# A change to a kernel

A Trainium2 kernel in raw Bass. Each change is traced through the code before it is run; then its result is given, and at the end why.

## The inputs

The reference program's inputs, by name, type and shape:

~~~text
x: float32 [8, 64, 512]
ctx_1024: float32 [8, 512, 512]
L0_xattn_Wg: float32 [512, 512]
L0_xattn_bg: float32 [512]
L0_xattn_Wo: float32 [512, 512]
L0_xattn_bo: float32 [512]
L0_attn_Wq: float32 [512, 512]
L0_attn_Wk: float32 [512, 512]
L0_attn_Wv: float32 [512, 512]
L0_attn_Wb: float32 [4, 512]
L0_attn_conv_q: float32 [512, 4]
L0_attn_conv_k: float32 [512, 4]
L0_attn_conv_v: float32 [512, 4]
L0_attn_fir_s: float32 [4, 128, 3]
L0_attn_fir_m: float32 [4, 128, 15]
L0_attn_fir_l: float32 [4, 128, 63]
L0_attn_gate_w: float32 [4, 5, 512]
L0_attn_gate_b: float32 [4, 5]
L0_attn_log_temp: float32 [4, 1]
L0_attn_eps_param: float32 [4, 1]
L0_attn_norm_w: float32 [128]
L0_attn_Wo: float32 [512, 512]
L0_ffn_gate_w: float32 [8, 512]
L0_ffn_gate_bias: float32 [8]
L0_ffn_w1: float32 [8, 512, 512]
L0_ffn_w3: float32 [8, 512, 512]
L0_ffn_w2: float32 [8, 512, 512]
L0_ffn_sw1: float32 [1024, 512]
L0_ffn_sw3: float32 [1024, 512]
L0_ffn_sw2: float32 [512, 1024]
~~~

## The kernel

This version passes the check below. Parts that the changes do not touch are left out, as marked.

~~~python
from contextlib import ExitStack
import numpy as np
import concourse.bass as bass
from concourse import mybir
P = 128
B, L, D = 8, 64, 512
TK = 512
H, DV = 4, 128
NT = B * L // P
PAIR = P // L
DC = D // P
NTOK = B * L
KS, KM, KL, KC = 3, 15, 63, 4
NE, NSH, FF = 8, 2, 512
NX = NE + NSH
FC = FF // P
# ... lines 17 to 23 stand in the diff
C_FIR = C_CONV + 3 * H * KC
C_NORM = C_FIR + H * (KS + KM)
C_GATE = C_NORM + 1
C_ROUT = C_GATE + DC * 24
NCOL = C_ROUT + DC * NE
R_BO = 0
R_GB = R_BO + D
R_TEMP = R_GB + H * NPROB
R_EPS = R_TEMP + H
R_RB = R_EPS + H
NROW = R_RB + NE
M_ID, M_INCL, M_BEFORE = 0, 1, 2
NMASK = 3
HF_ID, HF_STRICT, HF_L1 = 0, 1, 2
NLV = len(LEVELS)
NHALF = HF_L1 + 1 + len(LEVELS)
TOPK = 2
GB = 2
MINB = NTOK * TOPK // P
MAXB = MINB + NE - 1
PEEL = GB + 1
FIRST = MINB + 1 - PEEL
K_HALF = NMASK * P
K_THR = K_HALF + NHALF * L
K_NUM = K_THR + NTOK // P
NCONST = K_NUM + MAXB
F32 = mybir.dt.float32
# ... lines 51 to 55 left out
def perceiver_block(nc, x_in, ctx_in, ctxT_in, wg_in, wox_in, wqkv_in, wod_in, wffn_in, cols_in, rows_in,
                    masks_in, bg_in, zeros_in, firw_in, xs, ys, out):
    with ExitStack() as stack:
# ... lines 59 to 64 left out
        early = sb("early", [P, 3, 2048])
# ... lines 66 to 96 left out
        halves = consts[:, K_HALF:K_HALF + NHALF * L].rearrange("p (m n) -> p m n", n=L)
        bank = [stack.enter_context(nc.psum_tensor(f"bank{i}", [P, 512], F32)) for i in range(8)]
# ... lines 99 to 108 left out
        sq_b = early[:, 2, 1024:2048].rearrange("p (i n) -> p i n", i=2)
        flat = ring[:, :, :].rearrange("p t n -> p (t n)")
        wqkv = flat[:, 0:6144].rearrange("p (j c n) -> p j c n", j=3, c=DC)
        wod = flat[:, 6144:8192].rearrange("p (h n) -> p h n", h=H)
        vP, kP, qP, kbP, lt01, lt23, ttlt, att, tmmt, uP, bv = (
            flat[:, 8192 + 2048 * i:8192 + 2048 * (i + 1)].rearrange("p (h n) -> p h n", h=H) for i in range(11))
        def compact(block, i):
            return block.rearrange("p h n -> p (h n)")[:, 1024 * i:1024 * (i + 1)].rearrange("p (h n) -> p h n", h=H)
        lts = [compact(lt01, 0), compact(lt01, 1), compact(lt23, 0), compact(lt23, 1), compact(ttlt, 1)]
        tt, tm, mt = compact(ttlt, 0), compact(tmmt, 0), compact(tmmt, 1)
        def by_heads(v):
            return v[:, 0:NT * H].rearrange("p (t h) -> p t h", t=NT)
        def by_tile(v):
            return v.rearrange("p (t n) -> p t n", t=NT)
        def spread_half(which):
            return halves[:, which, :].unsqueeze(1).broadcast_to([P, NT, L])
        plane = [vP, kP, qP]
        sq2 = xnT[:, 0:2, :]
        yy = flat[:, 30720:31744].rearrange("p (h n) -> p h n", h=H)
        ct = spread_rows[0:24]
        sil = rows[:, R_BO:R_BO + D]
        raw1[0], raw3[0], raw2[0] = (early[:, i, :] for i in range(3))
        raws = [raw1, raw3, raw2]
        splits = [w1s, w3s, w2s]
# ... lines 133 to 139 stand in the diff
        def by_batch(v):
            return v.rearrange("p (b l) -> p b l", b=B)
        branch = [part[:, i] for i in range(3)]
        at = [0]
        def take(n):
            at[0] += n
            assert at[0] <= 1330
            return small[:, at[0] - n:at[0]]
        stats = take(NT * 6).rearrange("p (t n) -> p t n", t=NT)
        mv = take(NT * 2).rearrange("p (t n) -> p t n", t=NT)
        rs_in, rs_y, rs_a, rs_b = take(32), take(32), take(32), take(32)
        half = take(32)
        ones = take(2)
        mx, mc, nb, c0s, sm, rsm = (take(NT) for _ in range(6))
        lg = take(NT * 24).rearrange("p (t n) -> p t n", t=NT)
        gt = take(NT * 20).rearrange("p (t n) -> p t n", t=NT)
        gtm = take(NT * H)
        beta = take(NT * H).rearrange("p (t h) -> p t h", t=NT)
        itemp, epsc, epsm = take(H), take(H), take(H)
        ktr = take(32)
        cc = take(NT * 24).rearrange("p (t n) -> p t n", t=NT)
        orr = take(H * NT)
        rl = take(NT * NE).rearrange("p (t n) -> p t n", t=NT)
        prio = take(NE)
# ... lines 164 to 177 left out
        ld_ctxT = [sem(f"ld_ctxT{t}") for t in range(NT)]
        ld_ctx = [sem(f"ld_ctx{t}") for t in range(NT)]
        ld_bg = sem("ld_bg")
        ld_w1, ld_w3, ld_w2 = ([sem(f"ld_w{n}_{i}") for i in range(2)] for n in (1, 3, 2))
        ld_raw = [ld_w1, ld_w3, ld_w2]
        ld_xg = [sem(f"ld_xg{i}") for i in range(2)]
        st_y = [sem(f"st_y{i}") for i in range(2)]
        ld_yg = [sem(f"ld_yg{t}") for t in range(NT)]
        zeroed, placed = sem("zeroed"), sem("placed")
        w_hi = [sem(f"w_hi{i}") for i in range(3)]
        w_lo = [sem(f"w_lo{i}") for i in range(3)]
        ld_firw = [sem(f"ld_firw{h}") for h in range(H)]
        ld_stack = [sem(f"ld_stack{h}") for h in range(H)]
        stored = sem("stored")
        dve_step, act_step, pool_step = sem("dve_step"), sem("act_step"), sem("pool_step")
        names = ("pow_wanted", "pow_done", "pool_consts", "xn_ready", "xT_done", "xnT_ready", "y_done", "yT_ready",
                 "s_done", "bias_ready", "exp_done", "pT_done", "pT_ready",
                 "oT_done", "oT_ready", "proj_done", "x1_done", "gate_done", "gate_read", "gate_exp_wanted",
                 "gate_exp_done", "qkv_done", "lag0_done", "conv_done", "silu_done", "sq_done", "sumsq_done",
                 "vt_done", "bv_ready", "cc_ready", "ct_done", "ct_ready", "kq_done", "kq_ready", "kk_done",
                 "mt_ready", "at_done", "at_ready", "tt1_ready", "t1_done", "t1_ready", "lt_ready", "yl_done",
                 "yl_ready", "zz_done", "t_upd", "tt_upd", "u_done", "u_ready", "o_done",
                 "bc_done", "weighted", "summed", "o_ready", "osq_ready", "osum_done", "m_done", "x2_done", "rout_done",
                 "rout_read", "rexp_wanted", "rexp_done", "h1_done", "h3_done", "fsilu_done", "wod_scaled",
# ... lines 202 to 208 stand in the diff
            for_count[s.name] = for_count.get(s.name, 0) + 1
            ins.then_inc(s, 1)
            return for_count[s.name]
        def after(eng, ins, s):
            eng.wait_ge(s, signal(ins, s))
        def piece(which, r):
            return splits[which][r % 2][:, :, :].rearrange("p i (c n) -> p i c n", c=DC)
        def loaded(n, r):
            return 8 * (n - r % 2) + 16
        def expert_of(eng, j):
            return eng.value_load(expert_i[0:1, bass.ds(j, 1)], min_val=0, max_val=NE - 1)
        def first_of_last(eng):
            eng.wait_ge(S["expert_ready"], 1)
            return eng.value_load(expert_i[0:1, MAXB + GB - 1:], min_val=FIRST, max_val=MAXB - PEEL)
        block = stack.enter_context(nc.Block())
        @block.sync
        def _(sp):
            sp.dma_start(x[:, 0], x_in[0]).then_inc(ld_x[0], 16)
            sp.dma_start(consts[:], masks_in).then_inc(ld_masks, 16)
            for t in range(1, NT):
                sp.dma_start(x[:, t], x_in[t]).then_inc(ld_x[t], 16)
            sp.dma_start(wgT, wg_in).then_inc(ld_wg, 16)
            sp.dma_start(cols[:], cols_in).then_inc(ld_cols, 16)
            sp.dma_start(rows[:], rows_in).then_inc(ld_rows, 16)
            sp.dma_start(bgrow, bg_in).then_inc(ld_bg, 16)
            for t in range(NT):
                sp.dma_start(ring[:, t, 0:4096], ctxT_in[t]).then_inc(ld_ctxT[t], 16)
                sp.dma_start(ring[:, t, 4096:8192], ctx_in[t]).then_inc(ld_ctx[t], 16)
                if t == 0:
                    sp.dma_start(wox, wox_in).then_inc(ld_wox, 16)
            sp.wait_ge(S["oT_done"], 1)
            sp.dma_start(ring[:, 0, 0:6144], wqkv_in).then_inc(ld_wqkv, 16)
            sp.dma_start(ring[:, 0, 6144:8192], wod_in).then_inc(ld_wod, 16)
            def build_stack(h):
                sp.wait_ge(S["silu_done"], h + 1)
                if h == 0:
                    sp.wait_ge(S["proj_done"], NT)
                if h >= 2:
                    sp.wait_ge(S["fir_done"], h - 1)
                for j in range(STK):
                    for g in range(STK):
                        sp.dma_start(stack_f[h % 2][CG * j:CG * (j + 1), g, j:NTOK],
                                     vP[CG * g:CG * (g + 1), h, 0:NTOK - j]).then_inc(ld_stack[h], 16)
            def load_firw(h):
                if h < 2:
                    sp.wait_ge(S["qkv_done"], 3 * H)
                sp.dma_start(flat[:, FIRN * (h % 2):FIRN * (h % 2 + 1)], firw_in[h]).then_inc(ld_firw[h], 16)
            build_stack(0)
            build_stack(1)
            load_firw(0)
            load_firw(1)
            build_stack(2)
            load_firw(2)
# ... lines 262 to 267 stand in the diff
                             wffn_in[NE + e, :, 2048 * which:2048 * (which + 1)]).then_inc(ld_raw[which][e], 16)
            for e in range(NSH):
                load_shared(0, e)
                load_shared(1, e)
            load_shared(2, 0)
            sp.wait_ge(S["m_done"], NT * H)
            load_shared(2, 1)
            last_group = first_of_last(sp)
            def load_piece(j, r, which, expert):
                src = wffn_in[bass.ds(expert, 1), :, 2048 * which:2048 * (which + 1)].rearrange("o p n -> (o p) n")
                dst = raws[which][r % 2]
                sp.dma_start(dst[:, :] if r % 2 else dst, src).then_inc(ld_raw[which][r % 2], 16)
            def load_rows(j, r):
                if not isinstance(j, int) or j >= 2:
                    sp.wait_ge(S["xg_done"], j - 1)
                at = j * P
                sp.dma_start(xg[:, r % 2, :], xs[at:at + P] if isinstance(j, int) else xs[bass.ds(at, P)]).then_inc(
                    ld_xg[r % 2], 16)
            def load_up(j, r):
                expert = expert_of(sp, j)
                for which in range(2):
                    sp.wait_ge(w_lo[which], NSH + j - 1)
                    load_piece(j, r, which, expert)
                if isinstance(j, int) and j == 0:
                    sp.wait_ge(placed, 16 * TOPK * NT)
                load_rows(j, r)
            def load_down(j, r):
                expert = expert_of(sp, j)
                if isinstance(j, int) and j < NSH:
                    sp.wait_ge(S["sd_done"], NT)
                else:
                    sp.wait_ge(w_lo[2], j - 1)
# ... lines 300 to 304 left out
            with sp.Fori(0, last_group, GB) as done:
# ... lines 306 to 309 left out
            for t in range(NT):
                sp.wait_ge(S["acc_done"], t + 1)
                sp.dma_start(out[t], x[:, t]).then_inc(stored, 16)
            sp.wait_ge(stored, 16 * NT)
        @block.gpsimd
        def _(pool):
# ... lines 316 to 325 left out
            for pair in range(2):
                for l in range(NLV):
# ... lines 328 to 331 left out
            for h in range(H):
                pool.wait_ge(S["weighted"], 4 * h + 2)
                after(pool, pool.tensor_tensor(branch[0][:, h], branch[0][:, h], branch[1][:, h], ALU.add), pool_step)
                pool.wait_ge(S["weighted"], 4 * h + 4)
                after(pool, pool.tensor_tensor(branch[2][:, h], branch[2][:, h], vP[:, h], ALU.add), pool_step)
                pool.tensor_tensor(branch[0][:, h], branch[0][:, h], branch[2][:, h], ALU.add).then_inc(S["summed"], 1)
# ... lines 338 to 364 left out
        def _(pe):
# ... lines 366 to 387 left out
            def scores(t):
# ... lines 389 to 392 left out
                for c in range(DC):
                    for b in range(PAIR):
                        last = pe.matmul(bank[5 + t % 2][b * L:(b + 1) * L, :],
                                         yT[:, c, t * P + b * L:t * P + (b + 1) * L], ctxT[t][:, b, c, :],
                                         start=(c == 0), stop=(c == DC - 1))
                last.then_inc(S["s_done"], 1)
            def values(t):
# ... lines 400 to 409 left out
                else:
                    pe.wait_ge(S["o_kept"], t - 1)
                for k in range(TK // P):
                    for b in range(PAIR):
                        last = pe.matmul(bank[t % 2][b * L:(b + 1) * L, :],
                                         probsT_b[:, t % 2, k * P + b * L:k * P + (b + 1) * L], ctx[t][:, b, k, :],
                                         start=(k == 0), stop=(k == TK // P - 1))
                last.then_inc(S["pv_done"], 1)
            def turn_values(t):
                pe.wait_ge(S["o_kept"], t + 1)
# ... lines 420 to 445 left out
            pe.wait_ge(S["o_kept"], NT)
# ... lines 447 to 470 left out
                                     start=(c == 0), stop=(c == DC - 1))
                last.then_inc(S["qkv_done"], 1)
                if g == H:
                    gate_logits()
                if g >= H + 2:
                    sumsq(g - H - 2)
            for h in range(H):
                pe.wait_ge(S["silu_done"], h + 1)
                if h >= 2:
                    pe.wait_ge(S["bv_ready"], h - 1)
                for t in range(NT):
                    last = pe.transpose(bank[h % 2][:, t * P:(t + 1) * P], vP[:, h, t * P:(t + 1) * P], ident)
                last.then_inc(S["vt_done"], 1)
            sumsq(2 * H - 2)
            sumsq(2 * H - 1)
            def fir_rounds(h, lo, hi):
                for m in range(lo, hi):
                    if m == 0:
                        pe.wait_ge(S["stack_ready"], (STK - 1) * (h + 1))
                        pe.wait_ge(ld_firw[h], 16)
                        pe.wait_ge(S["fir_kept"], h)
                    for g in range(STK):
                        d = by_batch(bank[7][CG * g:CG * (g + 1), :])[:, :, STK * m:L]
                        v = stacked[h % 2][:, g, :, 0:L - STK * m]
# ... lines 495 to 500 stand in the diff
            for t in range(NT):
                last = pe.transpose(bank[3][0:24, t * P:(t + 1) * P], cc[:, t, :], ident)
            last.then_inc(S["ct_done"], 1)
            pe.wait_ge(S["ct_lo"], 1)
            def spread(dst, row):
                pick_row = ident_r[0:24, row:row + 1].broadcast_to([24, P])
                pe.wait_ge(S["identr_ready"], 1)
                pe.matmul(dst, pick_row, ct[:, 0, :], start=True, stop=False)
                return pe.matmul(dst, pick_row, ct[:, 1, :], start=False, stop=True)
            def coefficient(k, row):
                if k >= 2:
                    pe.wait_ge(S["kq_ready"], k - 1)
                spread(bank[5 + k % 2][:, :], row).then_inc(S["kq_done"], 1)
            for h in range(H):
                coefficient(h, H * NPROB + h)
            half_tiles = [(t, p) for t in range(NT) for p in range(PAIR)]
            def half_product(dst, left, right, width=L):
                for t, p in half_tiles:
                    s, d = slice(L * p, L * (p + 1)), slice(width * t, width * (t + 1))
                    last = pe.matmul(dst[s, d], left[s, L * t:L * (t + 1)], right(s, t), start=True, stop=True)
                return last
            def tile_of(v):
                return lambda s, t: v[s, L * t:L * (t + 1)]
            pe.wait_ge(S["bv_ready"], H)
            for h in range(H):
                pe.wait_ge(S["kq_ready"], h + 1)
                for t, p in half_tiles:
                    s = slice(t * P + L * p, t * P + L * (p + 1))
                    last = pe.matmul(bank[h][L * p:L * (p + 1), L * t:L * (t + 1)], kP[:, h, s], kbP[:, h, s],
# ... lines 530 to 533 left out
            fir_rounds(1, 0, FW // 2)
# ... lines 535 to 539 left out
            fir_rounds(1, FW // 2, FW)
            pe.wait_ge(S["kq_ready"], 2 * H)
            for h in range(H):
                if h == 3:
                    pe.wait_ge(S["at_ready"], 1)
# ... lines 545 to 548 left out
            def levels(pair, between):
                for l in range(NLV):
                    for hh in range(2):
                        h, n = 2 * pair + hh, 2 * (NLV * pair + l) + hh
# ... lines 553 to 555 left out
                        else:
                            pe.wait_ge(S["t_upd"], 2 * ((NLV - 1) * pair + l - 1) + hh + 1)
# ... lines 558 to 560 left out
                    for hh in range(2):
                        h, n = 2 * pair + hh, 2 * (NLV * pair + l) + hh
# ... lines 563 to 567 left out
                        last = half_product(bank[2 + hh][:, 0:NT * L], yy[:, h], tile_of(tt[:, h]))
                        if l < NLV - 1:
                            last = half_product(bank[2 + hh][:, NT * L:], tt[:, h], tile_of(yy[:, h]))
                        last.then_inc(S["zz_done"], 1)
                        between(2 * l + hh)
            def solved(h, b):
                pe.wait_ge(S["tt_upd"], 2 * (NLV * (h // 2 + 1) - 1) + h % 2 + 1)
                half_product(bank[b], tt[:, h], lambda s, t: bv[s, h, P * t:P * (t + 1)], P).then_inc(S["u_done"], 1)
            def attended(h, b):
                pe.wait_ge(S["u_ready"], h + 1)
                pe.wait_ge(S["at_ready"], H)
                for t in range(NT):
                    s = slice(t * P, (t + 1) * P)
                    last = pe.matmul(bank[b][:, s], uP[:, h, s], att[:, h, s], start=True, stop=True)
                last.then_inc(S["o_done"], 1)
            def square_sums(h, b):
                pe.wait_ge(S["osq_ready"], h + 1)
                for t in range(NT):
                    last = pe.matmul(bank[b][:, H * t + h:H * t + h + 1], sq2[:, h % 2, t * P:(t + 1) * P],
                                     ones[:, 0:1], start=True, stop=True)
                last.then_inc(S["osum_done"], 1)
            def weights_spread(step):
                for k in (2 * step, 2 * step + 1):
                    if k >= 2:
                        pe.wait_ge(S["weighted"], k - 1)
                    else:
# ... lines 594 to 600 stand in the diff
                        pe.wait_ge(S["u_ready"], 1)
                    solved(step, 6)
                if step == 2:
                    pe.wait_ge(S["fir_kept"], H)
                    attended(0, 7)
                if step == 4:
                    pe.wait_ge(S["o_ready"], 1)
                    attended(1, 7)
                if step == 6:
                    square_sums(0, 6)
                if step == 8:
                    square_sums(1, 6)
                if step < 8:
                    weights_spread(step)
            levels(0, between_first)
            levels(1, between_second)
            pe.wait_ge(S["weighted"], 4 * H)
            solved(2, 4)
            solved(3, 5)
            pe.wait_ge(S["o_ready"], 2)
            attended(2, 7)
            pe.wait_ge(S["pow_wanted"], 2 * NT + 2)
            attended(3, 6)
            pe.wait_ge(S["wod_scaled"], H)
            def out_projection(h, lo, hi):
                pe.wait_ge(S["o_ready"], h + 1)
                for t in range(lo, hi):
# ... lines 628 to 630 left out
                    pe.matmul(bank[n % 4][:, :], branch[0][:, h, t * P:(t + 1) * P], wod[:, h, :],
# ... lines 632 to 652 left out
            def products(dst, terms, first=True, final=True):
                for n, (lhsT, rhs) in enumerate(terms):
                    last = pe.matmul(dst, lhsT, rhs, start=(first and n == 0), stop=(final and n == len(terms) - 1))
# ... lines 656 to 733 left out
            def step(j, r, more=True):
# ... lines 735 to 744 left out
            for j in range(2):
                step(j, j)
            with pe.Fori(0, last_group, GB) as done:
                J = done + GB
                for r in (0, 1):
                    step(J + r, r)
            step(last_group + GB, 0, more=False)
# ... lines 752 to 754 left out
        def _(act):
            def store_xnT(layer, t):
# ... lines 757 to 761 left out
                act.activation(xnT[:, :, t * P:(t + 1) * P], bank[t % 2][:, :].rearrange("p (c n) -> p c n", c=DC),
                               ACT.Copy).then_inc(S["xnT_ready"], 1)
# ... lines 764 to 772 left out
            for t in range(NT):
# ... lines 774 to 776 left out
                if t >= 2:
                    act.wait_ge(S["pv_done"], t - 1)
                act.activation(probsT_b[:, t % 2, :], bank[7][:, :], ACT.Copy).then_inc(S["pT_ready"], 1)
                act.wait_ge(S["pv_done"], t + 1)
                act.wait_ge(S["rs_ready"], t + 1)
                if t >= 2:
                    act.wait_ge(S["oT_done"], t - 1)
                act.activation(o_b[:, t % 2, :], bank[t % 2][:, :], ACT.Copy,
                               scale=rsm[:, t:t + 1]).then_inc(S["o_kept"], 1)
# ... lines 786 to 796 left out
            def lag0(g):
                act.wait_ge(S["qkv_done"], g + 1)
                if g == 0:
                    act.wait_ge(S["oT_done"], NT)
                j, h = g // H, g % H
                w = C_CONV + (j * H + h) * KC + KC - 1
                act.activation(plane[j][:, h], bank[5 + g % 3][:, :], ACT.Copy,
                               scale=cols[:, w:w + 1]).then_inc(S["lag0_done"], 1)
            def silu(g):
                j, h = g // H, g % H
                act.wait_ge(S["conv_done"], g + 1)
                act.activation(plane[j][:, h], plane[j][:, h], ACT.Silu).then_inc(S["silu_done"], 1)
                if j > 0:
                    i = g - H
                    act.wait_ge(S["silu_done"], g + 1)
                    if i >= 2:
                        act.wait_ge(S["sumsq_done"], i - 1)
                    act.activation(sq_b[:, i % 2, :], plane[j][:, h], ACT.Square).then_inc(S["sq_done"], 1)
            lag0(0)
            for g in range(1, 3 * H):
                lag0(g)
                silu(g - 1)
                if g in (H + 2, H + 3):
                    gate_exp(g - H - 1)
            silu(3 * H - 1)
# ... lines 822 to 827 stand in the diff
            act.activation(ct[:, 0, :], bank[3][0:24, :], ACT.Copy).then_inc(S["ct_ready"], 1)
            keep_fir(1)
            for h in range(H):
                act.wait_ge(S["t1_done"], h + 1)
                act.activation(tm[:, h], bank[h][:, 0:NT * L], ACT.Copy).then_inc(S["t1_ready"], 1)
            def high(which, n, r):
                act.wait_ge(ld_raw[which][r % 2], loaded(n, r))
                raw = raws[which][r % 2]
                act.activation(splits[which][r % 2][:, 0, :], raw[:, :] if r % 2 else raw,
                               ACT.Copy).then_inc(w_hi[which], 1)
            def keep_solved(h, b):
                act.wait_ge(S["u_done"], h + 1)
                act.activation(uP[:, h], bank[b][:, :], ACT.Copy).then_inc(S["u_ready"], 1)
            def squares(h):
                act.wait_ge(S["o_ready"], h + 1)
                if h >= 2:
                    act.wait_ge(S["osum_done"], h - 1)
                act.activation(sq2[:, h % 2, :], branch[0][:, h], ACT.Square).then_inc(S["osq_ready"], 1)
            for pair in range(2):
                for l in range(NLV):
                    for hh in range(2):
                        h, n = 2 * pair + hh, 2 * (NLV * pair + l) + hh
                        act.wait_ge(S["yl_done"], n + 1)
                        if l >= 1:
                            act.wait_ge(S["zz_done"], n - 1)
# ... lines 853 to 858 stand in the diff
                    if pair == 1 and l == 2:
                        squares(0)
                        high(0, 0, 0)
                    if pair == 1 and l == 3:
# ... lines 863 to 868 stand in the diff
            squares(3)
            high(1, 0, 0)
            act.wait_ge(S["o_done"], H)
            high(0, 1, 1)
            high(1, 1, 1)
            act.wait_ge(S["m_done"], NT * H)
            for t in range(NT):
                act.wait_ge(S["xn_ready"], 2 * NT + t + 1)
                store_xnT(2, t)
                act.wait_ge(S["xnT_ready"], 2 * NT + t + 1)
                act.activation(xe[:, 0, :, t * P:(t + 1) * P], xnT[:, :, t * P:(t + 1) * P],
                               ACT.Copy).then_inc(S["xr_hi"], 1)
            act.wait_ge(S["rexp_wanted"], 1)
            act.activation(rl, rl, ACT.Exp).then_inc(S["rexp_done"], 1)
            def silu_of(n, b):
                act.wait_ge(S["h1_done"], n + 1)
                if not isinstance(n, int) or n >= 1:
                    act.wait_ge(S["prod_ready"], n)
                else:
                    act.wait_ge(S["xr_lo"], NT)
                act.activation(sil, bank[b][:, :], ACT.Silu).then_inc(S["fsilu_done"], 1)
            for n in range(NSH * FC):
                silu_of(n, 2 * (n % 2))
            def high_routed(j, r, which):
# ... lines 893 to 895 left out
            def high_down(j, r):
# ... lines 897 to 904 left out
                act.activation(w2s[r % 2][:, 0, :], raw[:, :] if r % 2 else raw, ACT.Copy).then_inc(w_hi[2], 1)
            def keep_rows(j, r):
# ... lines 907 to 909 left out
                act.activation(xgT[:, r % 2, 0, :], bank[6][:, :], ACT.Copy).then_inc(S["xg_hi"], 1)
            def turned(j, r):
# ... lines 912 to 914 left out
                act.activation(hTs[:, r % 2, 0, :], bank[2][:, :], ACT.Copy).then_inc(S["hT_hi"], 1)
            def keep_output(j, r):
# ... lines 917 to 919 left out
                act.activation(yout[:, r % 2, :], bank[3 + 4 * (r % 2)][:, :], ACT.Copy).then_inc(S["y_kept"], 1)
# ... lines 921 to 925 left out
            def step(j, r, more=True):
# ... lines 927 to 944 left out
            for j in range(2):
                step(j, j)
            with act.Fori(0, last_group, GB) as done:
                J = done + GB
                for r in (0, 1):
                    step(J + r, r)
            step(last_group + GB, 0, more=False)
# ... lines 952 to 956 left out
        def _(dve):
# ... lines 958 to 1010 left out
            def normalise(t):
                dve.wait_ge(S["exp_done"], t + 1)
                dve.reciprocal(rsm[:, t:t + 1], sm[:, t:t + 1]).then_inc(S["rs_ready"], 1)
# ... lines 1014 to 1043 left out
                do(dve.reciprocal(beta, beta))
                do(dve.tensor_tensor(gt, lg[:, :, 0:20], over_tokens(rows[:, R_GB:R_GB + 20], 20), ALU.add))
                for t in range(NT):
                    g3 = gt[:, t, :].rearrange("p (h n) -> p h n", h=H)
                    do(dve.tensor_tensor(g3, g3, itemp.unsqueeze(2).broadcast_to([P, H, NPROB]), ALU.mult))
                do(dve.tensor_reduce(gtm, gth, AX, ALU.max))
                after(dve, dve.tensor_tensor(gth, gth, spreadm, ALU.subtract), S["gate_exp_wanted"])
            def gating_3():
                dve.wait_ge(S["gate_exp_done"], 2)
                do(dve.tensor_reduce(gtm, gth, AX, ALU.add))
                do(dve.reciprocal(gtm, gtm))
                do(dve.tensor_tensor(gth, gth, spreadm, ALU.mult))
                do(dve.tensor_scalar(epsc, rows[:, R_EPS:R_EPS + H], 0.0, 0.2, ALU.max, ALU.min))
                do(dve.tensor_scalar(epsm, epsc, -float(NPROB), 1.0, ALU.mult, ALU.add))
                for t in range(NT):
                    g3 = gt[:, t, :].rearrange("p (h n) -> p h n", h=H)
                    do(dve.tensor_tensor(g3, g3, epsm.unsqueeze(2).broadcast_to([P, H, NPROB]), ALU.mult))
                    do(dve.tensor_tensor(g3, g3, epsc.unsqueeze(2).broadcast_to([P, H, NPROB]), ALU.add))
            for h in range(H):
                dve.wait_ge(ld_wod, 16)
                dve.tensor_scalar(wod[:, h, :], wod[:, h, :], cols[:, C_NORM:C_NORM + 1], None,
                                  ALU.mult).then_inc(S["wod_scaled"], 1)
            def lagged(dst, src, w, lag):
                d, s = by_batch(dst)[:, :, lag:L], by_batch(src)[:, :, 0:L - lag]
                return dve.scalar_tensor_tensor(out=d, in0=s, scalar=w, in1=d, op0=ALU.mult, op1=ALU.add)
# ... lines 1069 to 1081 stand in the diff
                    ins.then_inc(S["fir_taps"], 1)
            def clear_heads(h):
                dve.wait_ge(ld_stack[h], 16 * STK * STK)
                for j in range(1, STK):
                    heads = stack_f[h % 2][CG * j:CG * (j + 1)].rearrange("p g (b l) -> p (g b) l", b=B)
                    dve.memset(heads[:, :, 0:j], 0.0).then_inc(S["stack_ready"], 1)
            for g in range(3 * H):
                j, h = g // H, g % H
                dve.wait_ge(S["lag0_done"], g + 1)
                for lag in range(1, KC):
                    w = C_CONV + (j * H + h) * KC + KC - 1 - lag
                    ins = lagged(plane[j][:, h], bank[5 + g % 3][:, :], cols[:, w:w + 1], lag)
                    if lag < KC - 1:
                        do(ins)
                    else:
                        ins.then_inc(S["conv_done"], 1)
                if g >= H:
                    fir_taps(2 * (g - H), 2 * (g - H) + 2)
                if g == 2 * H + 2:
                    clear_heads(0)
                if g == H + 1:
                    gating_1()
                if g == H + 2:
                    gating_2()
# ... lines 1106 to 1125 left out
            for h in range(H):
                if h == 0:
                    dve.wait_ge(S["ct_ready"], 1)
                    dve.tensor_tensor(ct[:, 1, :], bank[3][0:24, :], ct[:, 0, :].bitcast(F32),
                                      ALU.subtract).then_inc(S["ct_lo"], 1)
                dve.wait_ge(S["kq_done"], h + 1)
                dve.tensor_tensor(kbP[:, h], kP[:, h], bank[5 + h % 2][:, :], ALU.mult).then_inc(S["kq_ready"], 1)
            for h in range(H):
                dve.wait_ge(S["kk_done"], h + 1)
                for t in range(NT):
                    s = slice(t * L, (t + 1) * L)
                    ins = dve.scalar_tensor_tensor(out=mt[:, h, s], in0=bank[h][:, s],
                                                   scalar=ktr[:, NT * h + t:NT * h + t + 1],
                                                   in1=halves[:, HF_STRICT, :], op0=ALU.mult, op1=ALU.mult)
                after(dve, ins, S["mt_ready"])
                t3 = by_tile(tt[:, h])
                do(dve.tensor_tensor(t3, by_tile(mt[:, h]), spread_half(HF_L1), ALU.mult))
                dve.tensor_tensor(t3, spread_half(HF_ID), t3, ALU.subtract).then_inc(S["tt1_ready"], 1)
            for h in range(H):
                dve.wait_ge(S["kq_done"], H + h + 1)
                dve.tensor_tensor(qP[:, h], qP[:, h], bank[5 + h % 2][:, :], ALU.mult).then_inc(S["kq_ready"], 1)
            fir_taps(4 * H, 6 * H)
            for h in range(H):
                dve.wait_ge(S["at_done"], h + 1)
                for t in range(NT):
                    s = slice(t * P, (t + 1) * P)
                    ins = dve.scalar_tensor_tensor(out=att[:, h, s], in0=bank[4 + h % 3][:, s],
                                                   scalar=ktr[:, NT * h + t:NT * h + t + 1],
                                                   in1=masks[:, M_INCL, :], op0=ALU.mult, op1=ALU.mult)
                    if t < NT - 1:
                        do(ins)
                    else:
                        ins.then_inc(S["at_ready"], 1)
            def update(pair, l, hh):
                h, n = 2 * pair + hh, 2 * (NLV * pair + l) + hh
                dve.wait_ge(S["zz_done"], n + 1)
# ... lines 1162 to 1178 stand in the diff
                    dve.tensor_tensor(dst, dst, bank[4 + k % 2][:, :], ALU.mult).then_inc(S["weighted"], 1)
            def add_attended(h, b):
                dve.wait_ge(S["summed"], h + 1)
                dve.wait_ge(S["o_done"], h + 1)
                dve.tensor_tensor(branch[0][:, h], branch[0][:, h], bank[b][:, :], ALU.add).then_inc(S["o_ready"], 1)
            def mean_square(lo, hi, b):
                dve.wait_ge(S["osum_done"], hi)
                v = by_heads(rs_in)[:, :, lo:hi]
                after(dve, dve.tensor_scalar(v, by_heads(bank[b])[:, :, lo:hi], 1.0 / DV, 1e-5, ALU.mult, ALU.add),
                      S["pow_wanted"])
            for n in range(2 * NLV):
                update(1, n // 2, n % 2)
                if n in (3, 5):
                    add_attended(n // 2 - 1, 7)
                if n < 2 * H:
                    weigh(n)
            mean_square(0, 2, 6)
            def low(which, n, r):
                dve.wait_ge(w_hi[which], n + 1)
                split, raw = splits[which][r % 2], raws[which][r % 2]
                dve.tensor_tensor(split[:, 1, :], raw[:, :] if r % 2 else raw, split[:, 0, :].bitcast(F32),
                                  ALU.subtract).then_inc(w_lo[which], 1)
            def head_rsqrt(lo, hi):
                a, b, v, y, o = (by_heads(r)[:, :, lo:hi] for r in (rs_a, rs_b, rs_in, rs_y, orr))
# ... lines 1203 to 1327 left out
            def step(j, r, more=True):
# ... lines 1329 to 1346 left out
            for j in range(2):
                step(j, j)
            with dve.Fori(0, last_group, GB) as done:
                J = done + GB
                for r in (0, 1):
                    step(J + r, r)
            step(last_group + GB, 0, more=False)
            turned(last_group + GB, 0)
            dve.wait_ge(S["x3_done"], NT)
            for t in range(NT):
                dve.wait_ge(ld_yg[t], 16 * TOPK)
                for k in range(TOPK):
                    ins = dve.scalar_tensor_tensor(out=x[:, t, :], in0=yg(k * NT + t), scalar=gates[:, k, t:t + 1],
                                                   in1=x[:, t, :], op0=ALU.mult, op1=ALU.add)
                    if k == 0:
                        do(ins)
                    else:
                        ins.then_inc(S["acc_done"], 1)
def kernel(**inputs):
    import concourse.bacc as bacc
    from concourse.bass_utils import run_bass_kernel_spmd
    a = {k: np.asarray(v) for k, v in inputs.items()}
    def chunks(w):
        return w.reshape(-1, P, w.shape[1]).transpose(1, 0, 2).reshape(P, -1)
    ctx = a["ctx_1024"]
# ... lines 1372 to 1382 stand in the diff
                           chunks(wgate), chunks(a["L0_ffn_gate_w"].T)], axis=1)
    row = np.concatenate([a["L0_xattn_bo"], a["L0_attn_gate_b"].ravel(), a["L0_attn_log_temp"].ravel(),
                          a["L0_attn_eps_param"].ravel(), a["L0_ffn_gate_bias"]])
    w1 = list(a["L0_ffn_w1"]) + list(a["L0_ffn_sw1"].reshape(NSH, FF, D))
    w3 = list(a["L0_ffn_w3"]) + list(a["L0_ffn_sw3"].reshape(NSH, FF, D))
    w2 = list(a["L0_ffn_w2"]) + list(a["L0_ffn_sw2"].reshape(D, NSH, FF).transpose(1, 0, 2))
    i, j = np.meshgrid(np.arange(P), np.arange(P), indexing="ij")
    same = i // L == j // L
    merge = [(i // (2 * m) == j // (2 * m)) & (i // m % 2 == 0) & (j // m % 2 == 1) for m in (1,) + LEVELS]
    masks = np.stack([i == j, same & (i <= j), i < j], axis=1).reshape(P, -1)
    halves = np.stack([m[:L, :L] for m in [i == j, same & (i < j)] + merge], axis=1).reshape(L, -1)
    masks = np.concatenate([masks, np.concatenate([halves] * PAIR), np.broadcast_to(P * np.arange(NT), (P, NT)),
                            np.broadcast_to(np.arange(MAXB), (P, MAXB))], axis=1).astype(np.float32)
    arrays = {
        "x_in": a["x"].reshape(NT, P, D),
        "ctx_in": by_tile,
        "ctxT_in": byT,
        "wg_in": chunks(a["L0_xattn_Wg"].T).reshape(P, DC, D),
        "wox_in": chunks(a["L0_xattn_Wo"]).reshape(P, DC, D),
        "wqkv_in": np.concatenate([chunks(a[f"L0_attn_W{s}"].T) for s in "vkq"], axis=1),
        "wod_in": chunks(a["L0_attn_Wo"].T),
        "wffn_in": np.stack([np.concatenate([chunks(p.T), chunks(q.T), chunks(r.T)], axis=1)
                             for p, q, r in zip(w1, w3, w2)]),
        "cols_in": cols,
        "rows_in": np.broadcast_to(row, (P, NROW)),
        "masks_in": masks,
        "bg_in": np.broadcast_to(a["L0_xattn_bg"], (P, D)),
        "zeros_in": np.zeros((MAXB * P, D), np.float32),
        "firw_in": firw.reshape(H, P, FIRN),
    }
    arrays = {k: np.ascontiguousarray(v) for k, v in arrays.items()}
# ... lines 1414 to 1419 left out
    return r.results[0]["out"].reshape(B, L, D)
~~~

## The check

Each version is built for the chip and then run in the instruction-level simulator with its race detector on. The run must end, and the outputs must be finite and agree with the reference within bounds. A version can fail by a data race, a semaphore race, a deadlock, NaN or inf, wrong values, a read of memory that it has not written, or a refusal by the build. The simulator fills memory that was never written with NaN and refuses most reads of bytes that still belong to an earlier tile.

## Change 1, to the kernel above

~~~diff
--- before.py
+++ after.py
@@ -17,7 +17,10 @@
 STK = 4
 FW = -(-KL // STK)
 CG = P // STK
-FIRN = STK * FW * CG
+FM = -(-KM // STK)
+FIRN = STK * (FW + FM) * CG
+VH = 2
+TAPS = KS * H + KM * VH
 LEVELS = (2, 4, 8, 16, 32)
 NPROB = 5
 C_CONV = 0
@@ -133,7 +136,7 @@
         hraw = hTe[0][:, 0:2, :]
         def yg(i):
             return hTe[i // FC][:, i % FC, :]
-        firw = [flat[:, FIRN * i:FIRN * (i + 1)].rearrange("p (g m n) -> p g m n", g=STK, m=FW) for i in range(2)]
+        firw = [flat[:, FIRN * i:FIRN * (i + 1)].rearrange("p (g m n) -> p g m n", g=STK, m=FW + FM) for i in range(2)]
         eflat = early[:, :, :].rearrange("p i n -> p (i n)")
         stack_f = [eflat[:, 2048 * i:2048 * (i + 1)].rearrange("p (g n) -> p g n", g=STK) for i in range(2)]
         stacked = [v.rearrange("p g (b l) -> p g b l", b=B) for v in stack_f]
@@ -202,7 +205,7 @@
                  "xr_hi", "xr_lo", "sel_ready", "pos_done", "expert_ready", "slot_ready",
                  "prod_ready", "sd_done", "xg_done", "xg_hi", "xg_lo", "x3_done", "rows_stored",
                  "hr_done", "hT_hi", "hT_lo", "ye_done", "y_kept", "acc_done", "c0_ready", "identr_ready",
-                 "rs_ready", "pv_done", "o_kept", "ct_lo", "fir_taps", "fir_done", "fir_kept", "stack_ready")
+                 "rs_ready", "pv_done", "o_kept", "ct_lo", "fir_taps", "fir_done", "fir_kept", "med_done", "med_kept", "stack_ready")
         S = {n: sem(n) for n in names}
         for_count = {}
         def signal(ins, s):
@@ -262,6 +265,7 @@
             build_stack(3)
             load_firw(3)
             sp.wait_ge(S["fir_done"], H)
+            sp.wait_ge(S["med_done"], H - VH)
             sp.wait_ge(S["sumsq_done"], 2 * H)
             def load_shared(which, e):
                 sp.dma_start(raws[which][e][:, :] if e else raws[which][e],
@@ -495,6 +499,16 @@
                         last = pe.matmul(d, firw[h % 2][:, g, m, :], v, start=(m == 0), stop=(m == FW - 1))
                     if m == FW - 1:
                         last.then_inc(S["fir_done"], 1)
+            def medium_rounds(h):
+                pe.wait_ge(S["at_ready"], H)
+                if h > VH:
+                    pe.wait_ge(S["med_kept"], h - VH)
+                for m in range(FM):
+                    for g in range(STK):
+                        d = by_batch(bank[6][CG * g:CG * (g + 1), :])[:, :, STK * m:L]
+                        v = stacked[h % 2][:, g, :, 0:L - STK * m]
+                        last = pe.matmul(d, firw[h % 2][:, g, FW + m, :], v, start=(m == 0), stop=(m == FM - 1))
+                last.then_inc(S["med_done"], 1)
             pe.wait_ge(S["conv_done"], 3 * H)
             fir_rounds(0, 0, FW)
             pe.wait_ge(S["cc_ready"], 1)
@@ -594,7 +608,10 @@
                         pe.wait_ge(S["at_ready"], H)
                     spread(bank[4 + k % 2][:, :], (k // 4) * NPROB + (0, 1, 2, 4)[k % 4]).then_inc(S["bc_done"], 1)
             def between_first(step):
-                fir_rounds(2 + step // NLV, FW * (step % NLV) // NLV, FW * (step % NLV + 1) // NLV)
+                h, s = 2 + step // NLV, step % NLV
+                fir_rounds(h, FW * s // NLV, FW * (s + 1) // NLV)
+                if s == NLV - 1:
+                    medium_rounds(h)
             def between_second(step):
                 if step < 2:
                     if step == 1:
@@ -822,6 +839,9 @@
             def keep_fir(h):
                 act.wait_ge(S["fir_done"], h + 1)
                 act.activation(branch[2][:, h], bank[7][:, :], ACT.Copy).then_inc(S["fir_kept"], 1)
+            def keep_medium(h):
+                act.wait_ge(S["med_done"], h - VH + 1)
+                act.activation(branch[1][:, h], bank[6][:, :], ACT.Copy).then_inc(S["med_kept"], 1)
             act.wait_ge(S["xT_done"], 2 * NT)
             keep_fir(0)
             act.wait_ge(S["ct_done"], 1)
@@ -853,6 +873,7 @@
                         act.activation(yy[:, h], bank[hh][:, 0:NT * L], ACT.Copy).then_inc(S["yl_ready"], 1)
                     if pair == 0 and l == NLV // 2:
                         keep_fir(2)
+                        keep_medium(2)
                     if pair == 1 and l == 0:
                         keep_solved(0, 6)
                         keep_solved(1, 6)
@@ -863,6 +884,7 @@
                         squares(1)
                 if pair == 0:
                     keep_fir(3)
+                    keep_medium(3)
             keep_solved(2, 4)
             keep_solved(3, 5)
             squares(2)
@@ -1069,13 +1091,14 @@
             def fir_taps(lo, hi):
                 for n in range(lo, hi):
                     medium, n0, off, taps = (0, 0, 0, KS) if n < KS * H else (1, KS * H, KS, KM)
-                    lag, h = (n - n0) // H, n % H
+                    heads = VH if medium else H
+                    lag, h = (n - n0) // heads, (n - n0) % heads
                     w = C_FIR + h * (KS + KM) + off + taps - 1 - lag
                     if n == 0:
                         dve.wait_ge(S["xT_done"], 2 * NT)
                         dve.wait_ge(S["silu_done"], H)
                     if lag:
-                        dve.wait_ge(S["fir_taps"], n - H + 1)
+                        dve.wait_ge(S["fir_taps"], n - heads + 1)
                         ins = lagged(branch[medium][:, h], vP[:, h], cols[:, w:w + 1], lag)
                     else:
                         ins = dve.tensor_scalar(branch[medium][:, h], vP[:, h], cols[:, w:w + 1], None, ALU.mult)
@@ -1162,17 +1185,19 @@
                 if l < NLV - 1:
                     dve.tensor_tensor(tm[:, h], tm[:, h], bank[2 + hh][:, NT * L:], ALU.subtract).then_inc(S["t_upd"], 1)
                 dve.tensor_tensor(tt[:, h], tt[:, h], bank[2 + hh][:, 0:NT * L], ALU.subtract).then_inc(S["tt_upd"], 1)
-            first, taps = 6 * H, (KS + KM - 6) * H
+            first, taps = 6 * H, TAPS - 6 * H
             for n in range(2 * NLV):
                 if n in (0, NLV - 1):
                     clear_heads(2 + (n > 0))
                 fir_taps(first + taps * n // (2 * NLV), first + taps * (n + 1) // (2 * NLV))
                 update(0, n // 2, n % 2)
-            dve.wait_ge(S["fir_taps"], (KS + KM) * H)
+            dve.wait_ge(S["fir_taps"], TAPS)
             def weigh(step):
                 for k in (2 * step, 2 * step + 1):
                     h = k // 4
                     dst = (branch[0], branch[1], branch[2], vP)[k % 4][:, h]
+                    if k % 4 == 1 and h >= VH:
+                        dve.wait_ge(S["med_kept"], h - VH + 1)
                     if k % 4 == 2:
                         dve.wait_ge(S["fir_kept"], h + 1)
                     dve.wait_ge(S["bc_done"], k + 1)
@@ -1372,11 +1397,15 @@
     by_tile = ctx.reshape(NT, PAIR, TK // P, P, D).transpose(0, 3, 1, 2, 4).reshape(NT, P, -1)
     byT = ctx.transpose(0, 2, 1).reshape(NT, PAIR, DC, P, TK).transpose(0, 3, 1, 2, 4).reshape(NT, P, -1)
     fir = np.concatenate([a["L0_attn_fir_s"], a["L0_attn_fir_m"]], axis=2).transpose(1, 0, 2)
-    firw = np.zeros((H, STK, CG, STK, FW, CG), np.float32)
+    firw = np.zeros((H, STK, CG, STK, FW + FM, CG), np.float32)
     f = a["L0_attn_fir_l"].reshape(H, STK, CG, KL)
     for lag in range(KL):
         for c in range(CG):
             firw[:, lag % STK, c, :, lag // STK, c] = f[:, :, c, KL - 1 - lag]
+    f = a["L0_attn_fir_m"].reshape(H, STK, CG, KM)
+    for lag in range(KM):
+        for c in range(CG):
+            firw[:, lag % STK, c, :, FW + lag // STK, c] = f[:, :, c, KM - 1 - lag]
     conv = np.stack([a[f"L0_attn_conv_{s}"].reshape(H, P, KC) for s in "vkq"]).transpose(2, 0, 1, 3)
     wgate = np.concatenate([a["L0_attn_gate_w"].reshape(H * NPROB, D), a["L0_attn_Wb"]]).T
     cols = np.concatenate([conv.reshape(P, -1), fir.reshape(P, -1), a["L0_attn_norm_w"].reshape(P, 1),
~~~

### Trace

1. Hunks in order.
- Constants: FW=16, FM=ceil(15/4)=4, CG=32, so FIRN goes from 2048 to 4·20·32=2560. VH=2, TAPS=3·4+15·2=42.
- `firw` views: two slots, flat 0:2560 and 2560:5120, with 20 rounds each.
- Semaphores `med_done` and `med_kept`.
- Sync: `wait_ge(S["med_done"], H - VH)` before the shared weight loads.
- PE: `medium_rounds(h)` into bank 6, called from `between_first` for heads 2 and 3.
- Act: `keep_medium` copies bank 6 to `branch[1][:, h]`, called after `keep_fir(2)` and after `keep_fir(3)`.
- DVE: medium taps only for heads 0 and 1, new totals, and a wait in `weigh`.
- Host: `firw` gains FM rounds filled from `fir_m`.

2. Flat space. Does slot 1, now ending at 5120, touch anything live? `wod` starts at 6144 and `vP` at 8192. `wqkv` occupies 0:6144 and is last read by the qkv matmuls. `load_firw` for h<2 waits `qkv_done >= 12`, so the extra 1024 columns are covered. Slot 0 ends at 2560 where slot 1 begins. Aliases in the left-out lines 66 to 96 cannot be read. No SBUF tensor grows.

3. Refill of the slots. `load_firw(2)` overwrites slot 0 after `build_stack(2)` waited `fir_done >= 1`. Head 0 has no medium rounds, so `fir_done` 1 is the last read of slot 0 and of stack 0. `load_firw(3)` follows `fir_done >= 2`; head 1 has none either. Both waits remain sufficient because VH=2 equals the number of slots.

4. Is the stack or `firw` overwritten while heads 2 and 3 are in the medium rounds? `raw1[0]` and `raw3[0]` are `early[:, 0]` and `early[:, 1]`, exactly the two stacks. Their DMAs now wait `fir_done >= 4` and `med_done >= 2`. Each `medium_rounds` increments once, so two calls give 2. The first split write is Act's `high(0, 0, 0)`, after Act's own `keep_medium(3)`, which waited `med_done >= 2`, and after `ld_raw`. Closed.

5. PE trips. NLV=5, so `between_first` runs steps 0 to 9. Steps 0 to 4 give h=2 with m ranges 0:3, 3:6, 6:9, 9:12, 12:16; step 4 then runs `medium_rounds(2)`. Steps 5 to 9 do head 3, and step 9 runs `medium_rounds(3)`. Stack and weights are ready: the m=0 waits of `fir_rounds` on `stack_ready` (9, then 12) and `ld_firw[h]` come earlier on the same PE stream.

6. Matmul shapes. Output is 32 partitions at 32g, 8 by (64-4m) columns: 512 at m=0, 416 at m=3, within one bank. Stationary is 128 by 32, moving is K=128. The start flag is at m=0 for each g. The Trainium skill's PSUM page says the clear covers the bank on the quadrants written, and each g has its own quadrant, so no start clears another g. Later m accumulate on columns already set by m=0. Sound.

7. Who held bank 6 before? `coefficient` with odd k (5+1), read by DVE, whose `kq_ready >= 8` PE awaited. Then attention products in `bank[4 + h % 3]`, h=2 being bank 6, read by DVE and signalled by `at_ready`. `medium_rounds` waits `at_ready >= 4`, past the third. DVE produces all four before its update loop, and PE at step 4 already depends on those updates, so the wait cannot cycle. Printed level products use banks 2 and 3; the Act copy reads `bank[hh]`, 0 and 1.

8. Head 3 against head 2 in bank 6: `h > VH` holds for 3 and waits `med_kept >= 1`. Act gives it in `keep_medium(2)` at l=2 of pair 0. Closed.

9. Who reuses bank 6 after head 3? `solved(0, 6)` in `between_second` step 0, with no wait on `med_kept` in its printed body. Question: can it write while Act still copies bank 6? Its `tt_upd >= 9` wait does not involve that copy. However, step 0 comes after the first zz product of pair 1, whose operand `yy[:, 2]` is written by Act after `keep_medium(3)` in Act's queue and signalled by `yl_ready` 11. The skill's PSUM page describes ScalarE's queue as strict FIFO and engine-attached updates as fired on completion, so `yl_ready` 11 means the bank 6 copy is over. The PE wait on `yl_ready` lies in left-out lines 563 to 567, but the product consumes `yy` and the semaphore exists for it. The order holds through that wait.

10. Deadlock at l=2. Act issues both yy copies (n=4, 5), then waits `fir_done >= 3` and `med_done >= 1`. PE reaches `between(4)` after the zz of n=4, needing nothing from Act beyond copies already made. DVE at n=4 runs `clear_heads(3)`, needing `ld_stack[3]`, which needs `fir_done >= 2`, reached before the levels. Step 5 of PE needs `fir_kept` 3, given by Act before `keep_medium(2)`. At the end Act waits `fir_done` 4 then `med_done` 2; step 9 needs only `med_kept` 1. No cycle.

11. DVE taps. n=0..11 are short, unchanged. n=12, 13 are lag 0 of heads 0 and 1; n=14 is lag 1 of head 0 and waits `fir_taps >= 13`, exactly the completion of n=12. n=41 gives (41-12)//2=14, head 1, and waits 40, the completion of n=39. The qkv loop issues 0:16, the next call 16:24, then first=24 with 18 taps over ten trips: 24, 25, 27 and so on to 42. The final wait is 42, equal to TAPS. Every index runs once.

12. `branch[1]` for heads 2 and 3: the tap index h is `(n - n0) % 2`, so DVE's taps no longer write them. Their sole writer before use is `keep_medium`. `weigh` reaches k=9 with h=2 waiting `med_kept >= 1` and k=13 with h=3 waiting 2. The pool reads follow `weighted` 10 and 14. Could Act's write collide with an older tenant of `part`? Act itself waited `xT_done >= 2*NT` before `keep_fir(0)`, and heads 2 and 3 come much later.

13. Host layout. `firw[:, lag % 4, c, :, 16 + lag // 4, c] = f[:, :, c, 14 - lag]`: both sides are (H, 4). Lag 14 lands in j=2, round 19. The j=3 entry of round 19 stays zero. The stack row group j holds v delayed by j, and round m shifts 4m, so the delay is lag. The DVE form uses column `off + taps - 1 - lag`, the same coefficient. H·128·2560 matches the reshape. Head starts are zeroed by `clear_heads`, and rows b are separated by `by_batch`.

14. Precision. Medium output of two heads now goes through the same matmul operand types as the long filter. The dtype of `ring` and `early` is left out; if it is float32r, rounding on 15 taps is of the kind the long branch with 63 taps already has. A small shift could move a near tie in the routing, which the page cannot settle.

15. Weighing. Semaphore counts, slot refills, bank 6 ownership, tap totals and the host layout all agree. The riskiest new access is Act's read of bank 6 for head 3 against `solved(0, 6)`, closed by Act's later `yl_ready` increment behind `act.activation(yy[:, h], ...)`. The residue is rounding near the router and unseen aliases. A pass is forecast.

Verdict before the run: it passes the check (chance of passing: 86 in 100).

### Result

The version passed the check. It also gave the right result on a Trainium2 chip.

## Why change 1 passed

A near version failed with a data race:

~~~text
RaceCondition: Single-core race (core 0)
WRITE(early) without proper synchronization with prior op READ(early) which is PE instruction #917, but this WRITE is only synchronized with PE instructions through #916. The current op is SDMA packets on HWDGE queue of SP (qSPDynamicHW) engines 0,1,2,3,4,5,6,7,8,9,10,11,12,13,14,15 (#89 on engine 0).
Prior Instruction I-1706 :  PE Matmult wait:S[med_kept]>=1 out=[dt.float32@bank6_set:[[512, 32], [1, 512]]] in=[dt.float32@early_set+2048:[[6144, 128], [1, 512]], dt.float32@ring_set+3072:[[32768, 128], [1, 32]]] start_tensor_calc=True stop_tensor_calc=False tile_size=(128, 32) tile_position=(0, 0) 
[cut]
~~~

From that version to this one:

~~~diff
--- before.py
+++ after.py
@@ -266,4 +266,5 @@
             load_firw(3)
             sp.wait_ge(S["fir_done"], H)
+            sp.wait_ge(S["med_done"], H - VH)
             sp.wait_ge(S["sumsq_done"], 2 * H)
             def load_shared(which, e):
~~~

The easiest place to break it is the reuse of the stacks in `early`. `stack_f[1]` is `eflat[:, 2048:4096]`, the same bytes as `raw3[0]`, and `medium_rounds(3)` reads them after the long rounds of head 3 have signalled `fir_done` for the fourth time. The long-filter wait alone therefore no longer marks the last read. The added `sp.wait_ge(S["med_done"], H - VH)` demands 2, one increment from each of heads 2 and 3.

The near version lacks only that line. Its message names PE #917, a matmul with `wait:S[med_kept]>=1`. On PE, only `medium_rounds(3)` issues that wait. Its operands fit: `early` at 2048 is slot 1, and `ring` at 3072 is 2560 + 16·32, the first medium round of slot 1. The SP write was ordered only through #916, likely the last long matmul of head 3. The writing DMA is likely `load_shared(1, 0)`, since `raws[1][0]` covers those bytes.

Slot 0 was safe even there. Head 2's medium rounds precede head 3's long rounds, and the Trainium skill's TensorE page says matmuls complete in program order. The rule that a write must be ordered after the last read comes from the message. The near version on a chip: not run.

The trace in hindsight. The forecast was right. Step 4 decided it: it identified the two stacks with `raw1[0]` and `raw3[0]` and closed their reload with `med_done >= 2`. Step 15 ranked bank 6 as the riskiest access, yet the near version broke at the stack reload.

Step 9 rested on a `yl_ready` wait in left-out lines; steps 2 and 12 could not see every alias. The simulator pass shows that its race detector found no such race. Step 14's doubt about rounding is settled as far as the check goes. The near version's message also prints both operands of the medium matmul as `dt.float32`. The correct result on the chip is a separate run and agrees.

To carry over. When a change adds later matmul reads of a buffer that a DMA will refill, check that the DMA's wait counts a semaphore raised by the new last read or by something ordered after it, such as a later matmul, not only by the reads that used to be last.
